# A change to a kernel

A Trainium2 kernel in raw Bass. Each change is traced through the code before it is run; then its result is given, and at the end why.

## The inputs

From the reference program:

~~~python
kernel_name = 'mk_macaron_d1_jaxref_r8_39ad1c'
~~~

The reference program's inputs, by name, type and shape:

~~~text
L0_attn_x: float32 [2, 1024, 128]
L0_attn_Wq: float32 [128, 128]
L0_attn_Wk: float32 [128, 128]
L0_attn_Wv: float32 [128, 128]
L0_attn_Wb: float32 [128, 4]
L0_attn_qc_w: float32 [128, 4]
L0_attn_kc_w: float32 [128, 4]
L0_attn_vc_w: float32 [128, 4]
L0_attn_fir_s: float32 [4, 32, 3]
L0_attn_fir_l: float32 [4, 32, 31]
L0_attn_gW1: float32 [640, 64]
L0_attn_gb1: float32 [64]
L0_attn_gW2: float32 [64, 4]
L0_attn_gb2: float32 [4]
L0_attn_temp: float32 [4]
L0_attn_eps_floor: float32 [4, 4]
L0_attn_onorm_w: float32 [32]
L0_attn_Wo: float32 [128, 128]
L0_ffn_gate_w: float32 [128, 8]
L0_ffn_gate_b: float32 [8]
L0_ffn_w1: float32 [8, 128, 512]
L0_ffn_b1: float32 [8, 512]
L0_ffn_w2: float32 [8, 512, 128]
L0_ffn_b2: float32 [8, 128]
~~~

## The kernel

This version passes the check below. Parts that the changes do not touch are left out, as marked.

~~~python
from contextlib import ExitStack
import concourse.bass as bass
from concourse import mybir
F32 = mybir.dt.float32
I32 = mybir.dt.int32
ALU = mybir.AluOpType
ACT = mybir.ActivationFunctionType
AX = mybir.AxisListType
P = 128
BANK = 512
LN_EPS = 1e-5
class Steps:
    def __init__(self, sem):
        self.sem, self.n = sem, 0
class Chain:
    def __init__(self, eng, steps):
        self.eng, self.steps, self.sem = eng, steps, steps.sem
# ... lines 18 to 26 left out
    def step(self, ins):
        self.link(ins)
        self.wait()
def moe_ffn(nc, rep, cst, mem, banks, NT, NE, F, lead=None):
# ... lines 31 to 37 left out
    X, xr, b1T, b2bc, a = mem["X"], mem["xr"], mem["b1T"], mem["b2bc"], mem["a"]
    XNT = mem["XNT"]
# ... lines 40 to 42 left out
    NB = 4
    ident, before, ones, gw, gb = cst["ident"], cst["before"], cst["ones"], cst["gw"], cst["gb"]
    with ExitStack() as ctx:
        def sb(name, shape, dt=F32):
            return ctx.enter_context(nc.sbuf_tensor(f"{name}_{rep}", shape, dt))
        sems = []
        def sem(name):
            sems.append(nc.alloc_semaphore(name=f"{name}_{rep}"))
            return sems[-1]
# ... lines 52 to 105 left out
        mv = mem["mv"]
        def tiles(c):
            return slice(c * CT, (c + 1) * CT)
# ... lines 109 to 166 left out
                def turn(c):
                    for t in range(c * CT, (c + 1) * CT):
                        pe.wait_ge(xn_ready, t + 1)
                        if t % CT == 0 and c >= 2:
                            pe.wait_ge(xnT_ready, c - 1)
                        tr = pe.transpose(pT[c % 2][:, t % CT * P:(t % CT + 1) * P], xr[:, t, 0:D], ident[:])
                    tr.then_inc(xnT_psum, 1)
                def logits(c):
                    pe.wait_ge(xnT_ready, c + 1)
                    if c >= 2:
                        pe.wait_ge(shifted, c - 1)
                    for t in range(c * CT, (c + 1) * CT):
                        mm = pe.matmul(pGate[c % 2][:, t % CT * NE:(t % CT + 1) * NE], XNT[:, t * P:(t + 1) * P], gw[:], start=True, stop=True)
                    mm.then_inc(gate_done, 1)
# ... lines 181 to 253 left out
                def exp(c):
                    act.wait_ge(shifted, c + 1)
                    act.activation(ex[:, tiles(c), :], lg[:, tiles(c), :], ACT.Exp).then_inc(exp_done, 1)
# ... lines 257 to 412 left out
def moments(ve, X, mem, ch, first, end, arrived=None):
    stats, mv = mem["stats"], mem["mv"]
    for n in range(first, end):
        if arrived is not None and n % 4 == 0:
            ve.wait_ge(arrived[n // 4], 16)
        bs = ve.bn_stats(stats[:, n, :], X[:, n, :])
    ch.step(bs)
    for n in range(first, end):
        ag = ve.bn_aggr(mv[:, n, :], stats[:, n, :])
    ch.step(ag)
def attn_project(nc, cst, mem, banks, B, L, NH, done):
    NT, NG, TB = B * L // P, B * L // BANK, 4
    DK = P // NH
    X, XN, XNT = mem["X"], mem["XN"], mem["XNT"]
    QT, KT, KBT, K, KB, V, VB, VP = (mem[n] for n in ("QT", "KT", "KBT", "K", "KB", "V", "VB", "VP"))
    ident = cst["ident"]
    TAPS, PAD, SHIFT = cst["convw"].shape[2], VP.shape[2] - L, 32
    with ExitStack() as ctx:
        def sb(name, shape, dt=F32):
            return ctx.enter_context(nc.sbuf_tensor(f"a_{name}", shape, dt))
        def sem(name):
            return ctx.enter_context(nc.semaphore(f"a_{name}"))
        vare, rstd = sb("vare", [P, NT]), sb("rstd", [P, NT])
        PRE = [sb(f"PRE{w}", [P, B, TAPS - 1 + L]) for w in range(2)]
        CV = [sb(f"CV{w}", [P, B, L]) for w in range(2)]
        Q = sb("Q", [P, NT, P])
        KR = sb("KR", [P, NT, P])
        SQ = [mem["FS"][:].rearrange("p b l -> p (b l)").rearrange("p (t c) -> p t c", c=P), XN]
# ... lines 441 to 592 left out
                ve.tensor_scalar(vare[:], mem["mv"][:, :, 1], LN_EPS, None, ALU.add).then_inc(var_ready, 1)
# ... lines 594 to 596 left out
                    ve.tensor_scalar(XN[:, n, :], X[:, n, :], mem["mv"][:, n, 0:1], rstd[:, n:n + 1],
                                     ALU.subtract, ALU.mult).then_inc(xn_ready, 1)
# ... lines 599 to 637 left out
def attn_delta(nc, cst, mem, banks, B, L, NH):
    C = 32
    NT, TB, DK = B * L // P, 4, P // NH
    CT = P // C
    TH = NT // B
    NG = NT // TB
    QT, KT, KBT, K, KB, V, VB, VP = (mem[n] for n in ("QT", "KT", "KBT", "K", "KB", "V", "VB", "VP"))
    FS, FL, FLt, DEL = (mem[n] for n in ("FS", "FL", "FLt", "DEL"))
    FIRT = cst["firT"]
    PAD = VP.shape[2] - L
# ... lines 648 to 651 left out
    CB = P // 4
    with ExitStack() as ctx:
        def sb(name, shape, dt=F32):
            return ctx.enter_context(nc.sbuf_tensor(f"d_{name}", shape, dt))
        def sem(name):
            return ctx.enter_context(nc.semaphore(f"d_{name}"))
        ATP = sb("ATP", [P, NG, BANK])
        TP = sb("TP", [P, NG, BANK])
        TMP = sb("TMP", [P, 2, BANK])
        TT = sb("TT", [P, 2, BANK])
        BD = sb("BD", [P, 4, TB * NH, P])
# ... lines 663 to 669 stand in the diff
        bd_zero, sb_zero = sem("bd_zero"), sem("sb_zero")
        at_psum, at_ready = sem("at_psum"), sem("at_ready")
        t_ready = sem("t_ready")
# ... lines 673 to 677 left out
        ut_psum, ut_ready = sem("ut_psum"), sem("ut_ready")
# ... lines 679 to 684 left out
        o_psum = sem("o_psum")
# ... lines 686 to 692 stand in the diff
        def blocks(ap):
            return ap.rearrange("p (s n) -> p s n", n=C)
        def all_blocks(ap):
            return blocks(ap).unsqueeze(2).to_broadcast([P, TB * NH, CT, C])
        def product(pe, bank, lhs, slot):
            for t in range(TB):
                for a in range(NH):
                    mm = pe.matmul(bank[a * C:(a + 1) * C, t * P:(t + 1) * P], lhs(t, a), BD[:, slot, t * NH + a, :], start=True, stop=True)
# ... lines 701 to 703 left out
        with nc.Block() as block:
            @block.tensor
            def _(pe):
                for g in range(NG):
                    if g >= 2:
                        pe.wait_ge(at_ready, g - 1)
                    for t in range(TB):
                        for c in range(CT):
                            for h in range(NH):
                                rows, cols = slice(h * DK, (h + 1) * DK), slice((g * TB + t) * P + c * C, (g * TB + t) * P + (c + 1) * C)
                                mm = pe.matmul(banks[6 + g % 2][h * C:(h + 1) * C, t * P + c * C:t * P + (c + 1) * C],
                                               KT[rows, cols], KBT[rows, cols], start=True, stop=True)
                    mm.then_inc(at_psum, 1)
                def transposes(i):
# ... lines 718 to 720 left out
                    for t in range(TB):
                        tr = pe.transpose(banks[2 + i % 2][:, t * P:(t + 1) * P], TP[:, i % NG, t * P:(t + 1) * P], cst["ident"][:])
# ... lines 723 to 848 left out
            def _(act):
# ... lines 850 to 853 left out
                for i in range(STEPS):
# ... lines 855 to 863 left out
                    act.activation(TT[:, i % 2, :], banks[2 + i % 2][:], ACT.Copy).then_inc(tt_ready, 1)
                    if (i + 1) * CH % CB == 0:
                        j = i * CH // CB
                        act.wait_ge(fir_psum, j + 1)
                        act.activation(FLt[:, :, j * CB:(j + 1) * CB], banks[6 + j % 2][:].rearrange("p (c n) -> p n c", n=NT),
                                       ACT.Copy).then_inc(fir_taken, 1)
                for g in range(NG):
# ... lines 871 to 876 left out
                    for a in range(CT):
                        cp = act.activation(spread_dst(g % 2, a), blocks(banks[2 + i % 2][a * C:(a + 1) * C, :]), ACT.Copy)
# ... lines 879 to 886 stand in the diff
                for g in range(NG + 1):
                    if g < NG:
# ... lines 889 to 891 left out
                        act.activation(OI[:, g % 2, :], banks[g][:], ACT.Copy).then_inc(oi_taken, 1)
                    if g > 0:
                        act.wait_ge(o_psum, g)
                        act.activation(DEL[:, (g - 1) * TB:g * TB, :], banks[3 + g][:].rearrange("p (t c) -> p t c", c=P), ACT.Copy)
            @block.gpsimd
            def _(gp):
# ... lines 898 to 903 stand in the diff
                    for b in range(B):
                        lag = f.shape[1] - 1 - k
                        src, coef = line(VP[:, b, PAD - lag:PAD - lag + L]), f[:, k:k + 1].unsqueeze(2).to_broadcast([P, L // P, P])
                        if n > 0:
                            gp.wait_ge(short_fir, n)
                        gp.tensor_tensor(line(FS[:, b, :]) if k == 0 else TAP[:], src, coef, ALU.mult).then_inc(short_fir, 1)
                        n += 1
                        if k > 0:
                            gp.wait_ge(short_fir, n)
                            gp.tensor_tensor(line(FS[:, b, :]), line(FS[:, b, :]), TAP[:], ALU.add).then_inc(short_fir, 1)
# ... lines 914 to 917 left out
            def _(ve):
# ... lines 919 to 929 left out
                def add(i):
# ... lines 931 to 933 left out
                for i in range(STEPS):
# ... lines 935 to 938 left out
                    ve.tensor_tensor(BD[:, 2 + i % 2, :, :].rearrange("p s (a n) -> p s a n", n=C), all_blocks(banks[i % 2][:]), mask, ALU.mult).then_inc(z_ready, 1)
# ... lines 940 to 947 left out
                def mask_scores(g):
                    if g == NG - 1:
                        ve.wait_ge(tt_psum, STEPS + NG)
                    for h in range(NH):
                        n = g * NH + h
# ... lines 953 to 958 stand in the diff
                    ve.wait_ge(ut_psum, g + 1)
# ... lines 960 to 965 stand in the diff
                ve.wait_ge(u0_ready, NG)
                def subtract(b, n):
                    c, tile = n % CT, b * TH + n // CT
                    rows = slice(c * C, (c + 1) * C)
                    ve.wait_ge(ws_psum, n * B + b + 1)
                    ve.tensor_tensor(U[rows, tile, :], U[rows, tile, :], banks[b][rows, 0:P], ALU.subtract).then_inc(u_ready, 1)
# ... lines 972 to 996 stand in the diff
            return ctx.enter_context(nc.sbuf_tensor(f"m_{name}", shape, dt))
        def sem(name):
# ... lines 999 to 1041 stand in the diff
                            pe.wait_ge(tr_taken, i - 1)
# ... lines 1043 to 1144 stand in the diff
                    for hp in range(NP):
                        i = c * NP + hp
                        act.wait_ge(gate_psum, i + 1)
                        act.activation(G[:, c % 2, hp, :], banks[4 + i % 4][:], ACT.Gelu, bias=cst["gb1"][:, 0:1]).then_inc(gelu_ready, 1)
                def exp(c):
# ... lines 1150 to 1159 stand in the diff
                def output(c):
# ... lines 1161 to 1191 stand in the diff
                mix_square(3)
                root(2)
# ... lines 1194 to 1196 left out
            def h3(ap):
                return ap.rearrange("p t (h d) -> p (t h) d", h=NH)
            def weight(c, br):
# ... lines 1200 to 1233 stand in the diff
                def logits(c):
                    l = lg[:, tiles(c), :, :].rearrange("p t h b -> p (t h) b")
                    m = mx[:, tiles(c), :].rearrange("p t h -> p (t h)")
                    ve.wait_ge(logit_psum, c + 1)
                    ve.tensor_tensor(l, banks[3][:, 0:TB * NH * NB].rearrange("p (r b) -> p r b", b=NB),
                                     cst["gb2"][:].unsqueeze(1).to_broadcast(flat), ALU.add).then_inc(logit_read, 1)
                    ve.wait_ge(logit_read, c + 1)
                    ch.step(ve.tensor_tensor(lg[:, tiles(c), :, :], lg[:, tiles(c), :, :],
                                             cst["rtemp"][:].unsqueeze(1).unsqueeze(3).to_broadcast([P, TB, NH, NB]), ALU.mult))
                    ch.step(ve.tensor_reduce(m, l, AX.X, ALU.max))
                    ve.tensor_tensor(l, l, by_row(m), ALU.subtract).then_inc(shifted, 1)
                def weights(c):
                    e = ex[:, tiles(c), :, :].rearrange("p t h b -> p (t h) b")
                    m = mx[:, tiles(c), :].rearrange("p t h -> p (t h)")
                    ve.wait_ge(exp_done, c + 1)
                    ch.step(ve.tensor_reduce(m, e, AX.X, ALU.add))
                    fl = lg[:, tiles(c), :, :]
                    ch.step(ve.tensor_tensor(fl, cst["floor"][:].unsqueeze(1).to_broadcast([P, TB, NH, NB]),
                                             mx[:, tiles(c), :].unsqueeze(3).to_broadcast([P, TB, NH, NB]), ALU.mult))
# ... lines 1253 to 1269 stand in the diff
                    ch.step(ve.tensor_reduce(o, h3(SQM[:, c % 2, :, :]), AX.X, ALU.add))
# ... lines 1271 to 1306 stand in the diff
                ve.wait_ge(x_added, 3)
                moments(ve, X, mem, ch, NT // 2, NT - TB)
                add_x(NG - 1)
def attn_consts(nc, stack, cst, a, banks, NH, bias_ready):
    C, DK, NB, NP = 32, P // NH, 4, NH // 2
    HID = P
    U_ = a["L0_attn_gW1"].shape[1]
    def sb(name, shape, dt=F32):
        return stack.enter_context(nc.sbuf_tensor(f"c_{name}", shape, dt))
# ... lines 1316 to 1322 stand in the diff
    SPAN = cst["firT"].shape[2]
    firp = sb("firp", [P, SPAN])
# ... lines 1325 to 1330 left out
    zeroed, loaded, step, masks, ps = sem("zeroed"), sem("loaded"), sem("step"), sem("masks"), sem("ps")
    wbr = cst["wbr"]
    NLOAD = [0]
    def load(sp):
        def ld(dst, src):
            sp.dma_start(dst, src).then_inc(loaded, 16)
# ... lines 1337 to 1356 left out
        for h in range(NH):
            rows, cols = slice(h * DK, (h + 1) * DK), slice(h % 2 * U_, (h % 2 + 1) * U_)
# ... lines 1359 to 1361 left out
    def make_masks(gp):
        n = [0]
        def sel_(dst, src, op, base, pattern, cm, last=False):
            gp.wait_ge(step, n[0])
            gp.affine_select(out=dst, in_=src, compare_op=op, fill=0.0, base=base, pattern=pattern,
                             channel_multiplier=cm).then_inc(step, 1)
            n[0] += 1
# ... lines 1369 to 1371 left out
        gp.memset(sel[:], 0.0).then_inc(step, 1)
# ... lines 1373 to 1379 stand in the diff
            ms_ = gp.memset(cst["quarter"][:, i, :].rearrange("p (b s) -> p b s", s=s)[:, :, 0:s // 2], 1.0)
# ... lines 1381 to 1388 stand in the diff
        sel_(cst["mmask"][:], cst["blk"][:], ALU.is_ge, 0, [[1, P]], -1)
        v = full[:, 0, :].rearrange("p (b c) -> p b c", c=2)[:, :, 1]
        sel_(v, v, ALU.is_equal, 0, [[-2, P // 2]], 1)
        for i in range(4):
            s = 4 << i
            v = cst["quarter"][:, i, :].rearrange("p (b s) -> p b s", s=s)[:, :, 0:s // 2]
# ... lines 1395 to 1400 stand in the diff
        gp.wait_ge(slide_ready, 1)
        for k in (1, 3):
            cp = gp.tensor_copy(slide[:, k * SPAN + 1:(k + 1) * SPAN + 1], cst["ident"][0:SPAN, 0:SPAN])
# ... lines 1404 to 1409 left out
    def taps(pe, first, end):
        pe.wait_ge(bias_ready, 3)
        if first == 0:
            pe.wait_ge(slide_ready, 2)
            pe.wait_ge(fir_in, 16)
            pe.transpose(banks[6][0:SPAN, 0:P], firp[:], cst["ident"][:]).then_inc(firp_psum, 1)
            pe.wait_ge(firp_taken, 1)
        for q in range(first, end):
            if q >= 2:
                pe.wait_ge(tap_taken, q - 1)
            for k in range(4):
                t = 4 * q + k
                mm = pe.matmul(banks[6 + q % 2][:, k * P:(k + 1) * P], slide[:, SPAN - 1 - t:5 * SPAN - 1 - t], firt[:], start=True, stop=True)
# ... lines 1423 to 1434 left out
    def finish(ve):
        ch = Chain(ve, cst["dve_steps"])
# ... lines 1437 to 1445 left out
        ve.tensor_scalar(cst["wo"][:], cst["wo"][:], onrep[:, 0:1], None, ALU.mult)
    def products(pe):
        pe.wait_ge(masks, 1)
        pe.wait_ge(loaded, NLOAD[0])
        for i in range(2):
            mm = pe.matmul(banks[2 + i][:], cst["blk"][:], wm[:].rearrange("p b n u -> p (b n u)")[:, i * BANK:(i + 1) * BANK], start=True, stop=True)
        mm.then_inc(ps, 1)
# ... lines 1453 to 1459 stand in the diff
        for k in range(4):
            tr = pe.transpose(banks[1][:, k * P:(k + 1) * P], wvs[:, k, :], cst["ident"][:])
        tr.then_inc(ps, 1)
        taps(pe, 3, SPAN // 4)
    def take_products(act):
        act.wait_ge(ps, 2)
        for k in range(4):
# ... lines 1467 to 1473 stand in the diff
    return load, zero, make_masks, make_slide, products, take_products, finish, clear_taps, load_taps, taps, take_taps
def program(nc, a):
    x, out = a["L0_attn_x"], a["out"]
    B, L, D = x.shape
    NT = B * L // P
    NE, _, F = a["L0_ffn_w1"].shape
    FC = F // P
    MAXT = NT + NE - 1
    NH = a["L0_attn_Wb"].shape[1]
    with ExitStack() as ctx:
        def sb(name, shape, dt=F32):
            return ctx.enter_context(nc.sbuf_tensor(name, shape, dt))
        def sem(name):
            return ctx.enter_context(nc.semaphore(name))
        banks = [ctx.enter_context(nc.psum_tensor(f"bank{i}", [P, BANK], F32)) for i in range(8)]
        WIDE, CAP = 2 * D + 2, NT * P + P
        xr = sb("xr", [P, NT, WIDE])
        X = xr[:, :, D + 2:WIDE]
        XN = xr[:, :, 0:D]
        XNT = sb("XNT", [P, NT * P])
        b1T = sb("b1T", [P, NE, FC])
        b2bc = sb("b2bc", [P, NE, D])
        cst = {
            "dve_steps": Steps(sem("dve_step")),
            "ident": sb("ident", [P, P]), "before": sb("before", [P, P]), "ones": sb("ones", [P, P]),
# ... lines 1499 to 1502 left out
            "wqkv": sb("wqkv", [P, 3, P]), "wvk": sb("wvk", [P, 4, P]), "convw": sb("convw", [P, 3, 4]), "wb": sb("wb", [P, NH]),
# ... lines 1504 to 1515 stand in the diff
        pad_stored = sem("pad_stored")
        mem["pad_stored"], mem["numbered"], mem["bias_ready"] = pad_stored, sem("numbered"), sem("bias_ready")
        start = ctx.enter_context(ExitStack())
        b2rows = start.enter_context(nc.sbuf_tensor("b2rows", [NE, D], F32))
# ... lines 1520 to 1524 left out
        def load_x(sp):
            for c in range(4):
                sp.dma_start(X[:, 4 * c:4 * c + 4, :], x.rearrange("b (n p) d -> p (b n) d", p=P)[:, 4 * c:4 * c + 4, :]).then_inc(x_in[c], 16)
# ... lines 1528 to 1567 left out
        with ExitStack() as attn:
            PAD = 32
            def ab(name, shape):
                mem[name] = attn.enter_context(nc.sbuf_tensor(name, shape, F32))
# ... lines 1572 to 1576 left out
            with ExitStack() as delta:
                def db(name, shape):
                    mem[name] = delta.enter_context(nc.sbuf_tensor(name, shape, F32))
# ... lines 1580 to 1605 left out
~~~

## The check

Each version is built for the chip and then run in the instruction-level simulator with its race detector on. The run must end, and the outputs must be finite and agree with the reference within bounds. A version can fail by a data race, a semaphore race, a deadlock, NaN or inf, wrong values, a read of memory that it has not written, or a refusal by the build. The simulator fills memory that was never written with NaN and refuses most reads of bytes that still belong to an earlier tile.

## Change 1, to the kernel above

~~~diff
--- before.py
+++ after.py
@@ -663,7 +663,6 @@
         OI = TMP
         WT = KBT
         UT = TMP
-        VSQ = BD[:, 0, :, :]
         U = mem["XN"]
         SB = TT[:, 0, 0:B * P].rearrange("p (b c) -> p b c", c=P)
         TAP = U[:, 0:L // P, :]
@@ -686,7 +685,6 @@
         short_fir = sem("short_fir")
         fir_psum, fir_taken = sem("fir_psum"), sem("fir_taken")
         fl_psum, fl_taken = sem("fl_psum"), sem("fl_taken")
-        vsq_ready = sem("vsq_ready")
         def spread_dst(slot, a):
             return BD[a * C:(a + 1) * C, slot, :, a * C:(a + 1) * C]
         M = [BD[:, 2, :, :], BD[:, 3, :, :]] + [m[:].rearrange("p g (s c) -> p (g s) c", c=P) for m in (ATP, TP)]
@@ -879,8 +877,6 @@
                     cp.then_inc(bd_ready, 1)
                     act.wait_ge(wt_psum, g + 1)
                     act.activation(WT[:, g * BANK:(g + 1) * BANK], banks[7][:], ACT.Copy).then_inc(wt_ready, 1)
-                act.wait_ge(ut_psum, NG)
-                act.activation(VSQ, V[:], ACT.Square).then_inc(vsq_ready, 1)
                 for g in range(NG):
                     act.wait_ge(fl_psum, g + 1)
                     act.activation(FL[:, g * BANK // L, g * BANK % L:g * BANK % L + BANK], banks[5 + g % 2 * 2][:], ACT.Copy).then_inc(fl_taken, 1)
@@ -898,6 +894,7 @@
                 gp.memset(BD[:, 0:2, :, :].rearrange("p s m c -> p (s m c)"), 0.0).then_inc(bd_zero, 1)
                 def line(ap):
                     return ap.rearrange("p (t c) -> p t c", c=P)
+                gp.wait_ge(t_ready, NG)
                 f = cst["firs"]
                 n = 0
                 for k in range(f.shape[1]):
@@ -953,6 +950,10 @@
                         ve.wait_ge(m_psum, n + 1)
                         ve.tensor_tensor(M[g].rearrange("p (t h) c -> p t h c", h=NH)[:, :, h, :], banks[4 + n % 2][:].rearrange("p (t c) -> p t c", c=P),
                                          cst["mmask"][:].unsqueeze(1).to_broadcast([P, TB, P]), ALU.mult).then_inc(m_ready, 1)
+                def largest(g):
+                    part = slice(g * TB, (g + 1) * TB)
+                    for br, src in ((3, V), (1, FLt)):
+                        ve.tensor_reduce(mem["ST"][:, part, br, :], src[:, part, :].rearrange("p t (h d) -> p t h d", h=NH), AX.X, ALU.max)
                 ve.wait_ge(tz_psum, STEPS)
                 for g in range(NG):
                     mask_scores(g)
@@ -960,6 +961,9 @@
                     if g >= 2:
                         ve.wait_ge(u0_psum, g - 1)
                     ve.tensor_copy(UT[:, g % 2, :], banks[6][:]).then_inc(ut_ready, 1)
+                    if g == 0:
+                        ve.wait_ge(fir_taken, P // CB)
+                    largest(g)
                     if g > 0:
                         take_u0(g - 1)
                 take_u0(NG - 1)
@@ -972,25 +976,18 @@
                 def state(b, n):
                     ve.wait_ge(s_psum, n * B + b + 1)
                     ve.tensor_tensor(SB[:, b, :], banks[2 + b][:, 0:P], cst["blk"][:], ALU.mult).then_inc(s_ready, 1)
-                def v_stats(c):
-                    part = slice(c * TB, (c + 1) * TB)
-                    ve.tensor_reduce(mem["ST"][:, part, 1, 3, :], V[:, part, :].rearrange("p t (h d) -> p t h d", h=NH), AX.X, ALU.max)
-                    ve.tensor_reduce(mem["ms"][:, part, 3, :], VSQ[:, part, :].rearrange("p t (h d) -> p t h d", h=NH), AX.X, ALU.add)
                 for n in range(STEPS_S):
                     subtract(0, n)
                     subtract(1, n)
                     state(0, n)
                     state(1, n)
-                    if n % 8 == 7:
-                        if n == 7:
-                            ve.wait_ge(vsq_ready, 1)
-                        v_stats(n // 8)
 def attn_mix(nc, cst, mem, banks, B, L, NH):
     NT, NG, TB, DK = B * L // P, B * L // BANK, 4, P // NH
     NB, NP = 4, NH // 2
     X, XNT, V, VP, FS, FL, FLt, DEL = (mem[n] for n in ("X", "XNT", "V", "VP", "FS", "FL", "FLt", "DEL"))
+    ST = mem["ST"]
     PAD = VP.shape[2] - L
-    R = 2 * NB * NH
+    R, LOW = NB * NH, 32
     ident = cst["ident"]
     with ExitStack() as ctx:
         def sb(name, shape, dt=F32):
@@ -999,43 +996,48 @@
             return ctx.enter_context(nc.semaphore(f"m_{name}"))
         FSt = sb("FSt", [P, NT, P])
         DELT = sb("DELT", [P, NT * P])
-        SQ = sb("SQ", [P, 2, 2, TB, P])
-        DSQ = sb("DSQ", [P, 2, TB, P])
-        SQM = sb("SQM", [P, 2, TB, P])
-        ST, ms = mem["ST"], mem["ms"]
-        STT = sb("STT", [R, NT * P])
+        SQ = sb("SQ", [P, 2, NB, BANK])
+        STT = sb("STT", [P, NT * P])
         G = sb("G", [P, 2, NP, BANK])
         lg = sb("lg", [P, NT, NH, NB])
         mx = sb("mx", [P, NT, NH])
         ex = sb("ex", [P, NT, NH, NB])
-        MIX = sb("MIX", [P, NT, P])
-        TMP = sb("TMP", [P, TB, P])
-        PM, PV = sb("PM", [P, 2, TB, P]), sb("PV", [P, 2, TB, P])
+        PW = sb("PW", [P, 2, NB, TB, P])
+        SQM = sb("SQM", [P, 2, TB, P])
+        MIX = sb("MIX", [P, 2, TB, P])
         os_ = sb("os", [P, NT, NH])
         ro = sb("ro", [P, NT, NH])
         OT = sb("OT", [P, 2, BANK])
         tr_psum, tr_taken = sem("tr_psum"), sem("tr_taken")
-        sq_ready, sq_read = sem("sq_ready"), sem("sq_read")
-        dsq_ready, dsq_read = sem("dsq_ready"), sem("dsq_read")
-        ms_ready, rms_ready = sem("ms_ready"), sem("rms_ready")
-        st_psum, st_taken = sem("st_psum"), sem("st_taken")
+        sq_early, sq_late = sem("sq_early"), sem("sq_late")
+        rows_clear = sem("rows_clear")
+        rms_psum, rms_taken, rms_ready = sem("rms_psum"), sem("rms_taken"), sem("rms_ready")
+        max_ready, max_psum, max_taken = sem("max_ready"), sem("max_psum"), sem("max_taken")
         gate_psum, gelu_ready = sem("gate_psum"), sem("gelu_ready")
         logit_psum, logit_read = sem("logit_psum"), sem("logit_read")
         shifted, exp_done = sem("shifted"), sem("exp_done")
-        weights_ready, pool_mix = sem("weights_ready"), sem("pool_mix")
-        mix_ready, mixsq_ready, os_ready, ro_ready = sem("mix_ready"), sem("mixsq_ready"), sem("os_ready"), sem("ro_ready")
+        weighted = sem("weighted")
+        mix_psum, mixsq_ready, os_ready, ro_ready = sem("mix_psum"), sem("mixsq_ready"), sem("os_ready"), sem("ro_ready")
         o_ready = sem("o_ready")
         oT_psum, oT_taken = sem("oT_psum"), sem("oT_taken")
         out_psum, x_added = sem("out_psum"), sem("x_added")
         tok = [FSt, FLt, DEL, V]
+        MAXES = (2, 4, 7, 8)
         def half(hp):
             return slice(hp * P // NP, (hp + 1) * P // NP)
         def tiles(c):
             return slice(c * TB, (c + 1) * TB)
+        def part(c):
+            return slice(c * BANK, (c + 1) * BANK)
+        def branch(c, br):
+            b, o = c * BANK // L, c * BANK % L
+            return (FS[:, b, o:o + BANK], FL[:, b, o:o + BANK], DELT[:, part(c)], VP[:, b, PAD + o:PAD + o + BANK])[br]
+        def rms_bank(c):
+            return banks[2 + c % 2]
         with nc.Block() as block:
             @block.tensor
             def _(pe):
-                def branches(c):
+                def turn_branches(c):
                     for k in range(2):
                         i = c * 2 + k
                         if i >= 2:
@@ -1043,102 +1045,135 @@
                         for t in range(TB):
                             n = c * TB + t
                             src = DEL[:, n, :] if k == 1 else FS[:, n * P // L, n * P % L:n * P % L + P]
-                            tr = pe.transpose(banks[i % 2][:, t * P:(t + 1) * P], src, ident[:])
+                            tr = pe.transpose(banks[k][:, t * P:(t + 1) * P], src, ident[:])
                         tr.then_inc(tr_psum, 1)
-                def stats(c):
-                    pe.wait_ge(rms_ready, c + 1)
-                    if c > 0:
-                        pe.wait_ge(st_taken, c)
-                    for t in range(TB):
-                        tr = pe.transpose(banks[2][0:R, t * P:(t + 1) * P], ST[:, c * TB + t, :, :, :].rearrange("p k b h -> p (k b h)"), ident[:])
-                    tr.then_inc(st_psum, 1)
                 def gate_bank(c, hp):
                     return banks[4 + (c * NP + hp) % 4]
-                def branch(c, br, hp):
-                    b, o = c * BANK // L, c * BANK % L
-                    return (FS[half(hp), b, o:o + BANK], FL[half(hp), b, o:o + BANK], DELT[half(hp), c * BANK:(c + 1) * BANK],
-                            VP[half(hp), b, PAD + o:PAD + o + BANK])[br]
                 def gate_early(c):
                     if c >= 2:
                         pe.wait_ge(gelu_ready, (c - 1) * NP)
                     for hp in range(NP):
-                        pe.matmul(gate_bank(c, hp)[:], cst["w1x"][:], XNT[:, c * BANK:(c + 1) * BANK], start=True, stop=False)
+                        pe.matmul(gate_bank(c, hp)[:], cst["w1x"][:], XNT[:, part(c)], start=True, stop=False)
                     for br in (0, 1, 3):
                         for hp in range(NP):
-                            pe.matmul(gate_bank(c, hp)[:], cst["wbr"][half(hp), br, hp, :], branch(c, br, hp), start=False, stop=False)
+                            pe.matmul(gate_bank(c, hp)[:], cst["wbr"][half(hp), br, hp, :], branch(c, br)[half(hp)], start=False, stop=False)
+                def squares(c):
+                    if c >= 2:
+                        pe.wait_ge(rms_taken, c - 1)
+                    if c == 3:
+                        pe.wait_ge(logit_read, 2)
+                    pe.wait_ge(sq_early, 2 * (c + 1))
+                    pe.wait_ge(sq_late, 2 * (c + 1))
+                    for k, br in enumerate((1, 3, 0, 2)):
+                        mm = pe.matmul(rms_bank(c)[LOW:LOW + R, :], cst["selr"][:, br, :], SQ[:, c % 2, br, :], start=(k == 0), stop=(k == NB - 1))
+                    mm.then_inc(rms_psum, 1)
+                def turn_max(c):
+                    pe.wait_ge(max_ready, MAXES[c])
+                    if c > 0:
+                        pe.wait_ge(max_taken, c)
+                    for t in range(TB):
+                        tr = pe.transpose(banks[2][0:R, t * P:(t + 1) * P], ST[:, c * TB + t, :, :].rearrange("p b h -> p (b h)"), ident[:])
+                    tr.then_inc(max_psum, 1)
                 def gate_late(c):
                     pe.wait_ge(tr_taken, 2 * c + 2)
                     for hp in range(NP):
-                        pe.matmul(gate_bank(c, hp)[:], cst["wbr"][half(hp), 2, hp, :], branch(c, 2, hp), start=False, stop=False)
-                    pe.wait_ge(st_taken, c + 1)
+                        pe.matmul(gate_bank(c, hp)[:], cst["wbr"][half(hp), 2, hp, :], branch(c, 2)[half(hp)], start=False, stop=False)
+                    pe.wait_ge(rms_ready, c + 1)
+                    pe.wait_ge(max_taken, c + 1)
                     for hp in range(NP):
-                        pe.matmul(gate_bank(c, hp)[:], cst["wst"][:, hp, :], STT[:, c * BANK:(c + 1) * BANK], start=False, stop=True).then_inc(gate_psum, 1)
+                        pe.matmul(gate_bank(c, hp)[:], cst["wst"][:, hp, :], STT[:, part(c)], start=False, stop=True).then_inc(gate_psum, 1)
                 def logits(c):
                     pe.wait_ge(gelu_ready, (c + 1) * NP)
                     if c >= 1:
                         pe.wait_ge(logit_read, c)
+                    if c == 0:
+                        pe.wait_ge(rms_taken, 2)
+                    if c == 2:
+                        pe.wait_ge(rms_taken, NG)
                     for t in range(TB):
                         for hp in range(NP):
                             o = t * NH * NB + hp * 2 * NB
                             mm = pe.matmul(banks[3][:, o:o + 2 * NB], G[:, c % 2, hp, t * P:(t + 1) * P], cst["w2bd"][:], start=True, stop=True)
                     mm.then_inc(logit_psum, 1)
+                def add_branches(c):
+                    if c < 2:
+                        pe.wait_ge(tr_taken, 2 * NG)
+                    else:
+                        pe.wait_ge(o_ready, c - 1)
+                    for br in range(NB):
+                        pe.wait_ge(weighted, c * NB + br + 1)
+                        mm = pe.matmul(banks[c % 2][:], ident[:], PW[:, c % 2, br, :, :].rearrange("p t c -> p (t c)"),
+                                       start=(br == 0), stop=(br == NB - 1))
+                    mm.then_inc(mix_psum, 1)
                 def turn(c):
                     pe.wait_ge(o_ready, c + 1)
-                    pe.wait_ge(tr_taken, 2 * NG)
-                    if c > 0:
+                    if c == 0:
+                        pe.wait_ge(rms_taken, NG)
+                        pe.wait_ge(max_taken, NG)
+                    else:
                         pe.wait_ge(oT_taken, c)
                     for t in range(TB):
-                        tr = pe.transpose(banks[1][:, t * P:(t + 1) * P], MIX[:, c * TB + t, :], ident[:])
+                        tr = pe.transpose(banks[2][:, t * P:(t + 1) * P], MIX[:, c % 2, t, :], ident[:])
                     tr.then_inc(oT_psum, 1)
                 def project(c):
                     pe.wait_ge(oT_taken, c + 1)
-                    if c > 0:
-                        pe.wait_ge(x_added, c)
+                    pe.wait_ge(gelu_ready, NG * NP)
                     for t in range(TB):
-                        mm = pe.matmul(banks[0][:, t * P:(t + 1) * P], OT[:, c % 2, t * P:(t + 1) * P], cst["wo"][:], start=True, stop=True)
+                        mm = pe.matmul(banks[4 + c][:, t * P:(t + 1) * P], OT[:, c % 2, t * P:(t + 1) * P], cst["wo"][:], start=True, stop=True)
                     mm.then_inc(out_psum, 1)
-                branches(0)
+                turn_branches(0)
                 gate_early(0)
-                branches(1)
+                turn_branches(1)
                 gate_early(1)
-                branches(2)
-                stats(0)
+                squares(0)
+                turn_max(0)
+                squares(1)
+                turn_max(1)
+                turn_branches(2)
                 gate_late(0)
-                branches(3)
-                stats(1)
                 gate_late(1)
+                turn_branches(3)
                 logits(0)
                 gate_early(2)
                 logits(1)
                 gate_early(3)
-                stats(2)
+                squares(2)
+                turn_max(2)
+                squares(3)
+                turn_max(3)
+                add_branches(0)
                 gate_late(2)
-                stats(3)
                 gate_late(3)
+                add_branches(1)
                 logits(2)
                 logits(3)
-                for c in range(NG):
+                for c in range(2):
+                    turn(c)
+                    project(c)
+                for c in range(2, NG):
+                    add_branches(c)
+                for c in range(2, NG):
                     turn(c)
                     project(c)
             @block.scalar
             def _(act):
                 def branches(c):
-                    if c >= 2:
-                        act.wait_ge(sq_read, (c - 2) * 2 + 2)
-                    act.activation(SQ[:, c % 2, 1, :, :], FLt[:, tiles(c), :], ACT.Square).then_inc(sq_ready, 1)
                     act.wait_ge(tr_psum, c * 2 + 1)
                     act.activation(FSt[:, tiles(c), :].rearrange("p t c -> p (t c)"), banks[0][:], ACT.Copy).then_inc(tr_taken, 1)
-                    act.wait_ge(tr_taken, c * 2 + 1)
-                    act.activation(SQ[:, c % 2, 0, :, :], FSt[:, tiles(c), :], ACT.Square).then_inc(sq_ready, 1)
+                    if c >= 2:
+                        act.wait_ge(rms_psum, c - 1)
+                    act.activation(SQ[:, c % 2, 0, :], branch(c, 0), ACT.Square).then_inc(sq_late, 1)
                     act.wait_ge(tr_psum, c * 2 + 2)
-                    act.activation(DELT[:, c * BANK:(c + 1) * BANK], banks[1][:], ACT.Copy).then_inc(tr_taken, 1)
+                    act.activation(SQ[:, c % 2, 2, :], banks[1][:], ACT.Square).then_inc(sq_late, 1)
+                    act.activation(DELT[:, part(c)], banks[1][:], ACT.Copy).then_inc(tr_taken, 1)
                 def roots(c):
-                    act.wait_ge(ms_ready, c + 1)
-                    act.activation(ST[:, tiles(c), 0, :, :].rearrange("p t b h -> p t (b h)"), ms[:, tiles(c), :, :].rearrange("p t b h -> p t (b h)"),
-                                   ACT.Sqrt).then_inc(rms_ready, 1)
+                    act.wait_ge(rms_psum, c + 1)
+                    act.wait_ge(rows_clear, 1)
+                    act.activation(STT[LOW:LOW + R, part(c)], rms_bank(c)[LOW:LOW + R, :], ACT.Sqrt, scale=1.0 / DK).then_inc(rms_taken, 1)
                 def rows(c):
-                    act.wait_ge(st_psum, c + 1)
-                    act.activation(STT[:, c * BANK:(c + 1) * BANK], banks[2][0:R, :], ACT.Copy).then_inc(st_taken, 1)
+                    act.wait_ge(max_psum, c + 1)
+                    act.wait_ge(rows_clear, 1)
+                    act.activation(STT[0:R, part(c)], banks[2][0:R, :], ACT.Copy).then_inc(max_taken, 1)
                 def gelu(c):
                     if c >= 2:
                         act.wait_ge(logit_psum, c - 1)
@@ -1150,10 +1185,10 @@
                     act.wait_ge(shifted, c + 1)
                     act.activation(ex[:, tiles(c), :, :], lg[:, tiles(c), :, :], ACT.Exp).then_inc(exp_done, 1)
                 def mix_square(c):
-                    act.wait_ge(mix_ready, c + 1)
+                    act.wait_ge(mix_psum, c + 1)
                     if c >= 2:
                         act.wait_ge(os_ready, c - 1)
-                    act.activation(SQM[:, c % 2, :, :], MIX[:, tiles(c), :], ACT.Square).then_inc(mixsq_ready, 1)
+                    act.activation(SQM[:, c % 2, :, :].rearrange("p t c -> p (t c)"), banks[c % 2][:], ACT.Square).then_inc(mixsq_ready, 1)
                 def root(c):
                     act.wait_ge(os_ready, c + 1)
                     act.activation(ro[:, tiles(c), :], os_[:, tiles(c), :], ACT.Sqrt).then_inc(ro_ready, 1)
@@ -1161,31 +1196,31 @@
                     act.wait_ge(oT_psum, c + 1)
                     if c >= 2:
                         act.wait_ge(out_psum, c - 1)
-                    act.activation(OT[:, c % 2, :], banks[1][:], ACT.Copy).then_inc(oT_taken, 1)
+                    act.activation(OT[:, c % 2, :], banks[2][:], ACT.Copy).then_inc(oT_taken, 1)
                 branches(0)
                 branches(1)
                 roots(0)
-                branches(2)
                 rows(0)
                 roots(1)
-                branches(3)
                 rows(1)
                 gelu(0)
                 gelu(1)
-                roots(2)
-                roots(3)
-                rows(2)
-                rows(3)
+                branches(2)
                 exp(0)
                 exp(1)
+                branches(3)
+                roots(2)
+                rows(2)
+                roots(3)
+                rows(3)
                 gelu(2)
                 gelu(3)
                 mix_square(0)
                 mix_square(1)
+                exp(2)
+                exp(3)
                 root(0)
                 root(1)
-                exp(2)
-                exp(3)
                 output(0)
                 output(1)
                 mix_square(2)
@@ -1200,34 +1235,28 @@
                 return ex[:, tiles(c), :, :].rearrange("p t h b -> p (t h) b")[:, :, br:br + 1].to_broadcast([P, TB * NH, DK])
             @block.gpsimd
             def _(gp):
+                gp.memset(STT[:], 0.0).then_inc(rows_clear, 1)
+                gp.wait_ge(rows_clear, 1)
                 for c in range(NG):
                     if c >= 2:
-                        gp.wait_ge(dsq_read, c - 1)
-                    gp.tensor_tensor(DSQ[:, c % 2, :, :], DEL[:, tiles(c), :], DEL[:, tiles(c), :], ALU.mult).then_inc(dsq_ready, 1)
-                for c in range(NG):
-                    gp.wait_ge(weights_ready, c + 1)
-                    pm, pv = PM[:, c % 2, :, :], PV[:, c % 2, :, :]
-                    if c >= 2:
-                        gp.wait_ge(mix_ready, c - 1)
-                    gp.tensor_tensor(h3(pm), h3(DEL[:, tiles(c), :]), weight(c, 2), ALU.mult).then_inc(pool_mix, 1)
-                    gp.tensor_tensor(h3(pv), h3(V[:, tiles(c), :]), weight(c, 3), ALU.mult).then_inc(pool_mix, 1)
+                        gp.wait_ge(rms_psum, c - 1)
+                        gp.wait_ge(rms_ready, 2)
+                    for br in (1, 3):
+                        gp.tensor_tensor(SQ[:, c % 2, br, :], branch(c, br), branch(c, br), ALU.mult).then_inc(sq_early, 1)
+                    if c % 2 == 1:
+                        gp.wait_ge(sq_early, 2 * (c + 1))
+                        for k in range(c - 1, c + 1):
+                            gp.wait_ge(rms_taken, k + 1)
+                            if k > 0:
+                                gp.wait_ge(rms_ready, k)
+                            gp.tensor_scalar(STT[LOW:LOW + R, part(k)], STT[LOW:LOW + R, part(k)], 1e-4, None, ALU.max).then_inc(rms_ready, 1)
             @block.vector
             def _(ve):
                 ch = Chain(ve, cst["dve_steps"])
-                def stats(c):
-                    ve.tensor_reduce(ST[:, tiles(c), 1, 2, :], DEL[:, tiles(c), :].rearrange("p t (h d) -> p t h d", h=NH), AX.X, ALU.max)
-                    ve.wait_ge(dsq_ready, c + 1)
-                    ve.tensor_reduce(ms[:, tiles(c), 2, :], DSQ[:, c % 2, :, :].rearrange("p t (h d) -> p t h d", h=NH), AX.X, ALU.add).then_inc(dsq_read, 1)
-                    for k, br in enumerate((1, 0)):
-                        if br == 0:
-                            ve.wait_ge(tr_taken, c * 2 + 1)
-                        ve.tensor_reduce(ST[:, tiles(c), 1, br, :], tok[br][:, tiles(c), :].rearrange("p t (h d) -> p t h d", h=NH), AX.X, ALU.max)
-                        ve.wait_ge(sq_ready, c * 2 + k + 1)
-                        ve.tensor_reduce(ms[:, tiles(c), br, :], SQ[:, c % 2, br, :, :].rearrange("p t (h d) -> p t h d", h=NH), AX.X, ALU.add).then_inc(sq_read, 1)
-                    ve.wait_ge(dsq_read, c + 1)
-                    ve.wait_ge(sq_read, (c + 1) * 2)
-                    m = ms[:, tiles(c), :, :].rearrange("p t b h -> p (t b h)")
-                    ve.tensor_scalar(m, m, 1.0 / DK, 1e-8, ALU.mult, ALU.max).then_inc(ms_ready, 1)
+                def largest(c, br):
+                    if br == 0:
+                        ve.wait_ge(tr_taken, 2 * c + 1)
+                    ve.tensor_reduce(ST[:, tiles(c), br, :], tok[br][:, tiles(c), :].rearrange("p t (h d) -> p t h d", h=NH), AX.X, ALU.max).then_inc(max_ready, 1)
                 flat = [P, TB * NH, NB]
                 def by_row(ap):
                     return ap.unsqueeze(2).to_broadcast(flat)
@@ -1253,17 +1282,12 @@
                     ch.step(ve.tensor_tensor(e, e, fl.rearrange("p t h b -> p (t h) b"), ALU.max))
                     ch.step(ve.tensor_reduce(m, e, AX.X, ALU.add))
                     ch.step(ve.reciprocal(m, m))
-                    ve.tensor_tensor(e, e, by_row(m), ALU.mult).then_inc(weights_ready, 1)
-                def mix(c):
-                    ve.wait_ge(weights_ready, c + 1)
-                    M = MIX[:, tiles(c), :]
-                    ve.tensor_tensor(h3(M), h3(FSt[:, tiles(c), :]), weight(c, 0), ALU.mult)
-                    ch.step(ve.tensor_tensor(h3(TMP[:]), h3(FLt[:, tiles(c), :]), weight(c, 1), ALU.mult))
-                    ch.step(ve.tensor_tensor(M, M, TMP[:], ALU.add))
-                    ve.wait_ge(pool_mix, 2 * c + 1)
-                    ch.step(ve.tensor_tensor(M, M, PM[:, c % 2, :, :], ALU.add))
-                    ve.wait_ge(pool_mix, 2 * c + 2)
-                    ve.tensor_tensor(M, M, PV[:, c % 2, :, :], ALU.add).then_inc(mix_ready, 1)
+                    ch.step(ve.tensor_tensor(e, e, by_row(m), ALU.mult))
+                def weigh(c):
+                    if c >= 2:
+                        ve.wait_ge(mix_psum, c - 1)
+                    for br in range(NB):
+                        ve.tensor_tensor(h3(PW[:, c % 2, br, :, :]), h3(tok[br][:, tiles(c), :]), weight(c, br), ALU.mult).then_inc(weighted, 1)
                 def mean_square(c):
                     ve.wait_ge(mixsq_ready, c + 1)
                     o = os_[:, tiles(c), :].rearrange("p t h -> p (t h)")
@@ -1271,36 +1295,42 @@
                     ve.tensor_scalar(o, o, 1.0 / DK, 1e-5, ALU.mult, ALU.add).then_inc(os_ready, 1)
                 def normalise(c):
                     ve.wait_ge(ro_ready, c + 1)
-                    ve.wait_ge(mix_ready, c + 1)
+                    ve.wait_ge(mix_psum, c + 1)
                     o = ro[:, tiles(c), :].rearrange("p t h -> p (t h)")
                     ch.step(ve.reciprocal(o, o))
-                    M = MIX[:, tiles(c), :]
-                    ve.tensor_tensor(h3(M), h3(M), ro[:, tiles(c), :].rearrange("p t h -> p (t h)").unsqueeze(2).to_broadcast([P, TB * NH, DK]), ALU.mult).then_inc(o_ready, 1)
+                    if c >= 2:
+                        ve.wait_ge(oT_psum, c - 1)
+                    ve.tensor_tensor(h3(MIX[:, c % 2, :, :]), banks[c % 2][:].rearrange("p (r d) -> p r d", d=DK),
+                                     o.unsqueeze(2).to_broadcast([P, TB * NH, DK]), ALU.mult).then_inc(o_ready, 1)
                 def add_x(c):
                     ve.wait_ge(out_psum, c + 1)
-                    ve.tensor_tensor(X[:, tiles(c), :], X[:, tiles(c), :], banks[0][:].rearrange("p (t c) -> p t c", c=P), ALU.add).then_inc(x_added, 1)
-                for c in range(NG):
-                    stats(c)
+                    ve.tensor_tensor(X[:, tiles(c), :], X[:, tiles(c), :], banks[4 + c][:].rearrange("p (t c) -> p t c", c=P), ALU.add).then_inc(x_added, 1)
+                for c, br in ((0, 2), (0, 0), (1, 2), (1, 0), (2, 2), (3, 2)):
+                    largest(c, br)
                 logits(0)
                 logits(1)
-                for c in range(2):
-                    weights(c)
-                    mix(c)
+                largest(2, 0)
+                weights(0)
+                weigh(0)
+                largest(3, 0)
+                weights(1)
+                weigh(1)
+                logits(2)
+                logits(3)
                 mean_square(0)
                 mean_square(1)
-                logits(2)
-                logits(3)
+                weights(2)
+                weigh(2)
                 normalise(0)
                 normalise(1)
-                for c in range(2, NG):
-                    weights(c)
-                    mix(c)
+                weights(3)
+                weigh(3)
                 add_x(0)
                 add_x(1)
+                ve.wait_ge(x_added, 2)
+                moments(ve, X, mem, ch, 0, NT // 2)
                 mean_square(2)
                 mean_square(3)
-                ve.wait_ge(x_added, 2)
-                moments(ve, X, mem, ch, 0, NT // 2)
                 normalise(2)
                 normalise(3)
                 add_x(2)
@@ -1316,7 +1346,7 @@
     def sem(name):
         return stack.enter_context(nc.semaphore(f"c_{name}"))
     wm, wr, wx = (sb(n, [P, NB, NP, P]) for n in ("wm", "wr", "wx"))
-    sel = sb("sel", [P, 8, 8, NH])
+    sel = sb("sel", [P, 8, 32, NH])
     onrep = sb("onrep", [P, 1])
     full = sb("full", [P, 2, P])
     wvs = sb("wvs", [P, 4, P])
@@ -1373,7 +1403,7 @@
         n[0] += 1
         gp.wait_ge(step, 1)
         for i in range(8):
-            gp.memset(sel[:, i, i, :], 1.0)
+            gp.memset(sel[:, i, i + 8 if i < NB else i - NB, :], 1.0)
         gp.memset(full[:, 0, :].rearrange("p (b s) -> p b s", s=2)[:, :, 1], 1.0)
         for i in range(4):
             s = 4 << i
@@ -1381,8 +1411,8 @@
         ms_.then_inc(step, 1)
         n[0] += 1
         v = sel[:].rearrange("p a b h -> p (a b) h")
-        sel_(v, v, ALU.is_ge, 0, [[0, 64], [-DK, NH]], 1)
-        sel_(v, v, ALU.is_ge, DK - 1, [[0, 64], [DK, NH]], -1)
+        sel_(v, v, ALU.is_ge, 0, [[0, 256], [-DK, NH]], 1)
+        sel_(v, v, ALU.is_ge, DK - 1, [[0, 256], [DK, NH]], -1)
         v = cst["blk"][:].rearrange("p (b c) -> p b c", c=C)
         sel_(v, v, ALU.is_ge, 0, [[-C, 4], [0, C]], 1)
         sel_(v, v, ALU.is_ge, C - 1, [[C, 4], [0, C]], -1)
@@ -1395,6 +1425,7 @@
             sel_(v, v, ALU.is_ge, -s // 2, [[-s, P // s], [0, s // 2]], 1)
             sel_(v, v, ALU.is_ge, s - 1, [[s, P // s], [0, s // 2]], -1)
         gp.wait_ge(step, n[0])
+        gp.tensor_copy(cst["selr"][:].rearrange("p i (b h) -> p i b h", h=NH), sel[:, 0:NB, 8:8 + NB, :])
         gp.tensor_copy(full[:, 1, :], cst["ident"][:]).then_inc(masks, 1)
     def make_slide(gp):
         gp.memset(slide[:], 0.0).then_inc(slide_ready, 1)
@@ -1453,7 +1484,7 @@
         pe.transpose(banks[1][:, 0:P], cst["wqkv"][:, 2, :], cst["ident"][:]).then_inc(ps, 1)
         for i in range(8):
             w = (wr, wx)[i // NB]
-            mm = pe.matmul(banks[0][0:8 * NH, 0:NP * P], sel[:, i, :, :].rearrange("p b h -> p (b h)"),
+            mm = pe.matmul(banks[0][:, 0:NP * P], sel[:, i, :, :].rearrange("p b h -> p (b h)"),
                            w[:, i % NB, :, :].rearrange("p n u -> p (n u)"), start=(i == 0), stop=(i == 7))
         mm.then_inc(ps, 1)
         pe.wait_ge(wv_scaled, 1)
@@ -1467,7 +1498,7 @@
             sc = act.activation(wvs[:, k, :], banks[1][:, 0:P], ACT.Copy, scale=cst["convw"][:, 2, k:k + 1])
         sc.then_inc(wv_scaled, 1)
         act.wait_ge(ps, 3)
-        act.activation(cst["wst"][:].rearrange("p n u -> p (n u)"), banks[0][0:8 * NH, 0:NP * P], ACT.Copy)
+        act.activation(cst["wst"][:].rearrange("p n u -> p (n u)"), banks[0][:, 0:NP * P], ACT.Copy)
         act.wait_ge(ps, 4)
         act.activation(cst["wvk"][:].rearrange("p k c -> p (k c)"), banks[1][:], ACT.Copy)
         take_taps(act, 3, SPAN // 4)
@@ -1504,12 +1535,11 @@
             "firs": sb("firs", [P, a["L0_attn_fir_s"].shape[2]]), "firT": sb("firT", [P, P, 32]),
             "w1x": sb("w1x", [P, P]), "gb1": sb("gb1", [P, 1]), "gb2": sb("gb2", [P, 4]), "rtemp": sb("rtemp", [P, NH]),
             "floor": sb("floor", [P, NH, 4]), "wo": sb("wo", [P, P]), "w2bd": sb("w2bd", [P, 8]),
-            "wbr": sb("wbr", [P, 4, 2, P]), "wst": sb("wst", [32, 2, P]),
+            "wbr": sb("wbr", [P, 4, 2, P]), "wst": sb("wst", [P, 2, P]), "selr": sb("selr", [P, 4, 4 * NH]),
         }
         xsort = nc.dram_tensor("xsort", (NE * CAP + P, WIDE), F32, kind="Internal").ap()
         xnext = nc.dram_tensor("xnext", (NT * P, D), F32, kind="Internal").ap()
-        ST, ms = sb("ST", [P, NT, 2, 4, NH]), sb("ms", [P, NT, 4, NH])
-        mem = {"ST": ST, "ms": ms, "stats": sb("stats", [P, NT, 6]), "mv": sb("mv", [P, NT, 2]), "X": X, "xr": xr, "XN": XN, "XNT": XNT, "b1T": b1T, "b2bc": b2bc, "a": a,
+        mem = {"ST": sb("ST", [P, NT, 4, NH]), "stats": sb("stats", [P, NT, 6]), "mv": sb("mv", [P, NT, 2]), "X": X, "xr": xr, "XN": XN, "XNT": XNT, "b1T": b1T, "b2bc": b2bc, "a": a,
                "xsort": xsort, "xnext": xnext}
         small_in, pool_step, consts, bias_psum = (sem(n) for n in ("small_in", "pool_step", "consts", "bias_psum"))
         x_in, x_back = ([sem(f"{n}{c}") for c in range(4)] for n in ("x_in", "x_back"))
~~~

### Trace

1. The hunks, in the order of the diff.
- Delta: `VSQ`, `vsq_ready`, the scalar square with its `ut_psum` wait, and `v_stats` go. The Pool engine gains `gp.wait_ge(t_ready, NG)`. `largest(g)` fills ST branches 3 and 1 on VectorE.
- Mix buffers: SQ becomes [P,2,NB,512], STT 128 rows, MIX two slots, PW new. DSQ, TMP, PM, PV and ms go.
- Mix tensor: squares summed by matmul into banks 2/3 rows 32..47; maxima transposed into bank 2 rows 0..15; branch sum by identity matmuls in banks 0/1; turn in bank 2; projection in banks 4..7.
- Mix scalar, Pool and vector: new squares, roots, clamps and orders.
- Consts: `sel` [P,8,32,NH], new `selr`, `wst` 128 rows. Program: ST [P,NT,4,NH].

2. Sizes. Old R = 2\*4\*NH equalled the 32 rows of `wst`, so NH = 4 and DK = 32. The FS slices use L with BANK pieces, the x load has 16 tiles in four chunks, and `MAXES` has four entries, so NT = 16, NG = 4, TB = 4. New R is 16.

3. Do STT rows match `wst` rows? `sel[:, i, i + 8 if i < NB else i - NB, :]` puts wr (i<4) at rows (8+i)\*4 = 32..47 and wx at rows 0..15. Roots write STT[32:48] and maxima STT[0:16], branch-major in both. The other `sel` columns are zero, so `wst` is zero there, and `gp.memset(STT[:], 0.0)` keeps NaN out of those rows. The select pattern 256 equals 8\*32. The match holds.

4. `selr` copies sel[:, 0:4, 8:12, :], shape [P,4,4,4], after `gp.wait_ge(step, n[0])`. No increment hangs on it; the next Pool copy increments `masks`. The two copies run on the same partition split per core, each core takes its share in order, and completion joins all eight cores. `products` waits `masks`, and mix comes much later. Closed.

5. Delta: is FLt complete when `largest(0)` reads it? ScalarE writes columns j\*32..j\*32+31 with one `fir_taken` each, and `ve.wait_ge(fir_taken, P // CB)` asks for 4 at g = 0, covering all 128 columns. The copies sit in ScalarE's STEPS loop, ahead of its NG loop. Could VectorE wait while blocking them? The PE's place for `fir_psum` is left out. VectorE has already passed tz_psum STEPS and ut_psum 1, and nothing printed makes the FIR depend on a later VectorE step. V comes from the earlier block.

6. Is `t_ready` able to reach NG? Its increments are left out. M for g = 2, 3 overwrites ATP and TP, which hold the T work, so that work ends before the last masks. Nothing printed makes it wait for the short FIR. Removing ScalarE's `ut_psum` wait leaves `fl_psum` in front of the FL copies; the wait guarded only BD slot 0, now unused.

7. Max counts. VectorE issues (0,2),(0,0),(1,2),(1,0),(2,2),(3,2), then (2,0), then (3,0). Both parts of c are complete at 2, 4, 7, 8, which is `MAXES`. Branches 1 and 3 were filled in delta.

8. Is SQ reuse ordered? c = 2 reuses slot 0: ScalarE waits rms_psum 1 and Pool waits rms_psum 1, both set by `squares(0)`, the reader. Counts 2\*(c+1) on `sq_early` and `sq_late` match two increments per chunk each. Bank 1 is squared and then copied; `tr_taken` rides on the later ScalarE instruction in a strict FIFO, so bank 1 is rewritten only after both.

9. Bank 2 shared by rows 32..47 and 0..15: can PE's `turn_max(0)` write while ScalarE's `roots(0)` reads? Yes, nothing orders them. They lie in quadrants 1 and 0; the Trainium skill's PSUM page measures different quadrants of one bank as clean and zero regions as per bank × quadrant. Bytes are disjoint. The four square matmuls are consecutive, so no other start falls inside that group. Outputs starting at 32 are legal column tiles.

10. Bank 3. `logits(0)` waits rms_taken 2, so `roots(1)` is done. `squares(3)` waits logit_read 2; `logits(2)` waits rms_taken 4. Bank 2 at `turn(0)` waits rms_taken 4 and max_taken 4. Closed.

11. STT handoff: ScalarE root → rms_taken k+1 → Pool `tensor_scalar` max 1e-4 → rms_ready k+1 → PE. Both STT writers on ScalarE wait `rows_clear`. The clamp max(sqrt(m), 1e-4) equals the old sqrt(max(m, 1e-8)). The root carries scale 1/DK. Pool touches only SBUF here, which it may.

12. Deadlock, first half. PE runs to `turn_max(1)` needing max_taken 1; ScalarE supplies it after `branches(0,1)` and `roots(0)`. `gate_late(0)` needs rms_ready 1, reached after Pool's c = 1 squares. `turn_branches(3)` needs tr_taken 5 and 6, from `branches(2)`, which ScalarE reaches after `gelu(0,1)`; those need gate_psum 4, already issued. `exp(0)`, `exp(1)` need VectorE's logits, and PE issues `logits(0,1)` before `squares(2)`. `squares(3)` needs `branches(3)`, whose tr_psum 8 is already out.

13. Second half. `turn_max(3)` needs max_ready 8, after `weigh(0)`, which needs exp_done 1: available. `add_branches(0)` needs weighted 4 and tr_taken 8: available. `add_branches(1)` needs exp_done 2: available. `logits(2,3)` need gelu 6 and 8, whose gate_late calls precede. VectorE does `logits(2,3)` before `mean_square(0)`, and ScalarE does `mix_square(0,1)` before `exp(2)`: no crossing. `turn(0)` needs o_ready 1, after `weights(2)`/`weigh(2)` with exp_done 3 and mix_psum 1: reached.

14. Tail. `add_branches(2)` rewrites bank 0 after o_ready 1; normalise(0) follows mean_square(0), hence also ScalarE's square of that bank. PW slot 0 reuse waits mix_psum 1, and MIX slot 0 reuse waits oT_psum 1. Projection banks 4..7 wait gelu_ready 8, one bank per chunk. PE does `add_branches(2,3)` before `turn(2)`, and VectorE has done `weigh(3)` before `add_x(0)`. ScalarE's square of chunk 2 waits os_ready 1. It drains.

15. FSt reads in `weigh(c)` follow `largest(c, 0)` and its tr_taken wait on the same engine. The last softmax multiply is now `ch.step`, ordering it before `weigh`. Normalise has one PSUM tensor input, legal for VectorE.

16. Space. Mix drops SQ 8, DSQ 4, MIX 8, TMP 2, PM 4, PV 4 = 30 KiB and takes SQ 16, MIX 4, PW 16 = 36. ST and ms give back about 1 + 1 KiB, and `selr` takes 0.25. Delta, with a 32 KiB BD and more, only shrinks. `sel` grows 3 KiB in the constants' scope; the peak there cannot be formed from the printed lines.

17. Weighing: no fault is met. The riskiest new access is bank 2 split between PE and ScalarE, closed by `LOW = 32` placing the two uses in separate quadrants. Leftover doubt lies in the unprinted `t_ready` increments and the space total. The forecast is a pass.

Verdict before the run: it passes the check (chance of passing: 80 in 100).

### Result

The version passed the check. It also gave the right result on a Trainium2 chip.

## Why change 1 passed

A near version failed with a data race:

~~~text
PsumBankConflict: PSUM bank conflict (core 0): PE WRITE(bank5) and the earlier PE WRITE(bank5) both use PSUM bank 5, partitions 0-31, and nothing orders them: the earlier instruction is PE instruction #2398 and engine PE is only synchronized with PE instructions through #2380. PSUM collision: two Tensor Engine matmuls from different row tiles (stationary operands at SBUF partitions 64 and 0, tiling mode 64x128) write the same PSUM bank quadrant (partitions 0-127 and 0-127) without ordering. The PE array runs different row tiles of one tiling mode concurrently; on trn2 this is NRT error 1004 (PSUM_COLLISION) at 4 or more fp32 columns per matmul and silently wrong sums at 1-2 columns.
[cut]
~~~

From that version to this one:

~~~diff
--- before.py
+++ after.py
@@ -998,5 +998,5 @@
         DELT = sb("DELT", [P, NT * P])
         SQ = sb("SQ", [P, 2, NB, BANK])
-        STT = sb("STT", [LOW + R, NT * P])
+        STT = sb("STT", [P, NT * P])
         G = sb("G", [P, 2, NP, BANK])
         lg = sb("lg", [P, NT, NH, NB])
@@ -1169,4 +1169,5 @@
                 def roots(c):
                     act.wait_ge(rms_psum, c + 1)
+                    act.wait_ge(rows_clear, 1)
                     act.activation(STT[LOW:LOW + R, part(c)], rms_bank(c)[LOW:LOW + R, :], ACT.Sqrt, scale=1.0 / DK).then_inc(rms_taken, 1)
                 def rows(c):
@@ -1235,5 +1236,5 @@
             @block.gpsimd
             def _(gp):
-                gp.memset(STT[0:LOW, :], 0.0).then_inc(rows_clear, 1)
+                gp.memset(STT[:], 0.0).then_inc(rows_clear, 1)
                 gp.wait_ge(rows_clear, 1)
                 for c in range(NG):
@@ -1346,5 +1347,5 @@
         return stack.enter_context(nc.semaphore(f"c_{name}"))
     wm, wr, wx = (sb(n, [P, NB, NP, P]) for n in ("wm", "wr", "wx"))
-    sel = sb("sel", [P, 8, 12, NH])
+    sel = sb("sel", [P, 8, 32, NH])
     onrep = sb("onrep", [P, 1])
     full = sb("full", [P, 2, P])
@@ -1411,6 +1412,6 @@
         n[0] += 1
         v = sel[:].rearrange("p a b h -> p (a b) h")
-        sel_(v, v, ALU.is_ge, 0, [[0, 96], [-DK, NH]], 1)
-        sel_(v, v, ALU.is_ge, DK - 1, [[0, 96], [DK, NH]], -1)
+        sel_(v, v, ALU.is_ge, 0, [[0, 256], [-DK, NH]], 1)
+        sel_(v, v, ALU.is_ge, DK - 1, [[0, 256], [DK, NH]], -1)
         v = cst["blk"][:].rearrange("p (b c) -> p b c", c=C)
         sel_(v, v, ALU.is_ge, 0, [[-C, 4], [0, C]], 1)
@@ -1484,5 +1485,5 @@
         for i in range(8):
             w = (wr, wx)[i // NB]
-            mm = pe.matmul(banks[0][0:12 * NH, 0:NP * P], sel[:, i, :, :].rearrange("p b h -> p (b h)"),
+            mm = pe.matmul(banks[0][:, 0:NP * P], sel[:, i, :, :].rearrange("p b h -> p (b h)"),
                            w[:, i % NB, :, :].rearrange("p n u -> p (n u)"), start=(i == 0), stop=(i == 7))
         mm.then_inc(ps, 1)
@@ -1498,5 +1499,5 @@
         sc.then_inc(wv_scaled, 1)
         act.wait_ge(ps, 3)
-        act.activation(cst["wst"][:].rearrange("p n u -> p (n u)"), banks[0][0:12 * NH, 0:NP * P], ACT.Copy)
+        act.activation(cst["wst"][:].rearrange("p n u -> p (n u)"), banks[0][:, 0:NP * P], ACT.Copy)
         act.wait_ge(ps, 4)
         act.activation(cst["wvk"][:].rearrange("p k c -> p (k c)"), banks[1][:], ACT.Copy)
@@ -1535,5 +1536,5 @@
             "w1x": sb("w1x", [P, P]), "gb1": sb("gb1", [P, 1]), "gb2": sb("gb2", [P, 4]), "rtemp": sb("rtemp", [P, NH]),
             "floor": sb("floor", [P, NH, 4]), "wo": sb("wo", [P, P]), "w2bd": sb("w2bd", [P, 8]),
-            "wbr": sb("wbr", [P, 4, 2, P]), "wst": sb("wst", [48, 2, P]), "selr": sb("selr", [P, 4, 4 * NH]),
+            "wbr": sb("wbr", [P, 4, 2, P]), "wst": sb("wst", [P, 2, P]), "selr": sb("selr", [P, 4, 4 * NH]),
         }
         xsort = nc.dram_tensor("xsort", (NE * CAP + P, WIDE), F32, kind="Internal").ap()
~~~

The place where this could most easily break is `gate_late`. Bank 5 is `gate_bank(c, 1)` for c = 0 and 2; for c = 1 and 3 it is bank 7. The branch matmuls there read `cst["wbr"][half(hp), br, hp, :]`, which for hp = 1 is partitions 64 to 127, a 64-row tile starting at 64. The last matmul into the same bank reads `cst["wst"][:, hp, :]` with `STT[:, part(c)]`.

In the near version `wst` was `[48, 2, P]`, starting at partition 0. The message reports PE writes to bank 5 from stationary operands "at SBUF partitions 64 and 0, tiling mode 64x128". The one at 0 is the `wst` matmul, the only writer of bank 5 that the repair changes; the one at 64 is a `wbr` matmul of hp = 1, likely that of branch 2. The rule comes from the message, and the PSUM page agrees: different row tiles of one tiling mode may not write one bank quadrant unordered.

Here `"wst": sb("wst", [P, 2, P])` and `STT = sb("STT", [P, NT * P])` make that matmul use all 128 rows, so it is no 64-row tile at 0. The extra rows are harmless: `sel` has 32 blocks, `banks[0][:, 0:NP * P]` fills every `wst` row, and `gp.memset(STT[:], 0.0)` zeroes the unused `STT` rows. As the memset now covers rows 32 to 47, `roots` also waits `rows_clear`. Before the change `wst` had 32 rows; a different tiling mode likely protected it.

The trace in hindsight. The outcome was right, but the trace never tested the row tiles of the gate banks. Step 3 came nearest: it showed that the added `wst` and `STT` rows are harmless, not why they are there. Step 17's choice of bank 2 as riskiest missed bank 5.

Step 6 is false in "BD slot 0, now unused": `spread_dst(g % 2, a)` still writes slot 0; only the `VSQ` alias went.

The other recounted numbers hold: maxima at 2, 4, 7, 8; 30 against 36 KiB; `sel` from 1 to 4 KiB.

The `t_ready` increments in step 6, the FIR order in step 5 and the space peak in step 16 rested on left-out lines; the pass settles that `t_ready` is reached and that the space suffices.

To carry over. When a change alters how many partitions a matmul's stationary operand spans, list every matmul into the same PSUM bank quadrant with its start partition and row-tile size, and check that no two different row tiles of one tiling mode write it unordered.
